# A change to a kernel

A Trainium2 kernel in raw Bass. Each change is traced through the code before it is run; then its result is given, and at the end why.

## The inputs

From the reference program:

~~~python
kernel_name = 'mk_adaln_d2_jaxref_r4_410e2c'
~~~

The reference program's inputs, by name, type and shape:

~~~text
L0_attn_x: float32 [8, 512, 256]
L0_attn_W_qkv: float32 [768, 256]
L0_attn_b_qkv: float32 [768]
L0_attn_W_out: float32 [256, 256]
L0_attn_b_out: float32 [256]
L0_ffn_cn_w1: float32 [256, 256]
L0_ffn_cn_b1: float32 [256]
L0_ffn_cn_w2: float32 [256, 128]
L0_ffn_cn_b2: float32 [128]
L0_ffn_cn_w3: float32 [128, 64]
L0_ffn_cn_b3: float32 [64]
L0_ffn_cn_w4: float32 [64, 1]
L0_ffn_cn_b4: float32 [1]
L0_ffn_gc_w1: float32 [256, 128]
L0_ffn_gc_b1: float32 [128]
L0_ffn_gc_w2: float32 [128, 64]
L0_ffn_gc_b2: float32 [64]
L0_ffn_gc_w3: float32 [64, 1]
L0_ffn_gc_b3: float32 [1]
L0_ffn_adaptive_range: float32 [1]
L0_c: float32 [8, 256]
L0_wmod: float32 [256, 1536]
L1_attn_W_qkv: float32 [3072, 256]
L1_attn_W_out: float32 [256, 512]
L1_ffn_gate_w: float32 [8, 256]
L1_ffn_w1: float32 [8, 256, 1024]
L1_ffn_w2: float32 [8, 1024, 256]
L1_c: float32 [8, 256]
L1_wmod: float32 [256, 1536]
~~~

## The kernel

This version passes the check below. Parts that the changes do not touch are left out, as marked.

~~~python
import concourse.bass as bass
from concourse import mybir
F32 = mybir.dt.float32
BF16 = mybir.dt.bfloat16
I32 = mybir.dt.int32
ALU = mybir.AluOpType
ACT = mybir.ActivationFunctionType
AX = mybir.AxisListType
P = 128
B, T, D = 8, 512, 256
NT = T // P
KC = D // P
EPS = 1e-5
H0, HD0, LB = 16, 16, 64
NBLK = T // LB
NR = P // 32
# ... lines 17 to 28 stand in the diff
ROWS = [[GA], [GA, GB]]
GROUPS = [(0, 6), (6, 2)]
GROUP_ROWS = [slice(0, 6 * E), slice(64, 64 + 2 * E)]
def block0_chunks(b):
    yield [("x0", b, 0)]
    yield []
    yield [("norm", b, 0)]
    yield []
    yield [("ga0_load", b, 0), ("feat", b, 0)]
    for c in range(KC):
        yield [("kq", b, c)]
    for half in range(2):
        yield [("v", b, half)]
    for n in range(NBLK + 3):
        if n < NBLK:
            yield [("sc0", b, n)]
        if 0 <= n - 1 < NBLK:
            yield [("tp0", b, n - 1)]
        if 0 <= n - 2 < NBLK:
            yield [("pv0", b, n - 2)]
        if 0 <= n - 3 < NBLK:
            yield [("fold0", b, n - 3)]
    for pair in range(NT // 2):
        yield [("out0", b, pair)]
    yield [("norm", b, 1)]
    yield []
    yield [("feat", b, 1)]
    for i in range(3):
        yield [("gc", b, i)]
    for cycle in range(CYCLES):
        yield [("cn1", b, cycle)]
        yield [("cn2", b, cycle)]
        yield [("cn3", b, cycle)]
        yield [("cn4", b, cycle)]
        yield []
    yield [("gate0", b, 0)]
    yield [("fin0", b, 0), ("norm", b, 2)]
# ... lines 66 to 96 stand in the diff
        yield [("out1", b, pair)]
    yield [("norm_t", b, 0)]
    yield []
    yield [("feat_t", b, 0)]
    yield [("gate", b, 0)]
    yield [("probs", b, 0)]
NTAIL = 8
def choose_chunks(group):
    yield []
    for i in range(CAP // 8):
        yield [("top", group, i)]
    yield [("rank", group, 0)]
    yield [("pos", group, 0)]
NCHOOSE = 19
def experts_chunks(pair, first):
    yield [("e_load", pair, 0), ("pick", pair, 0)]
    if first:
        yield [("e_weights", pair, 1)]
    yield [("gather", pair, 0), ("turn_e", pair, 0), ("pick", pair, 1)]
    for u in range(NG):
        yield [("hidden", pair, u)]
        steps = []
        if u == 2:
            steps.append(("split", pair, 1))
        if u == E + 2 and pair + 1 < B // 2:
            steps.append(("split", pair + 1, 0))
        if u + 1 < NG:
            steps.append(("gather", pair, u + 1))
        yield steps
        steps = []
        if u > 0:
            steps.append(("scatter", pair, u - 1))
        if u + 1 < NG:
            steps.append(("turn_e", pair, u + 1))
        if u + 2 < NG:
            steps.append(("pick", pair, u + 2))
        if u - 1 == E - 1:
            steps.append(("store", pair, 0))
# ... lines 135 to 152 stand in the diff
                else:
                    order += chunk
    while live:
        for x in list(live):
            chunk = next(x[0], None)
            if chunk is None:
# ... lines 159 to 164 stand in the diff
    first = [c for c in block0_chunks(0)][4:]
    beside = [[("silu", 1, 0)], [("cols", 1, 0)], [("rows", 1, 0)], [("w1_load", 0, 0)]]
    for chunk in first:
        order += chunk
        if beside:
            order += beside.pop(0)
# ... lines 171 to 209 stand in the diff
            at[step, b, n, i] = bank, had[bank]
    return at, had
class Arena:
    def __init__(self, nc, at, end):
        self.nc, self.at, self.end = nc, (at + 31) // 32 * 32, end
# ... lines 215 to 227 left out
        self.xn = sb(name + "_xn", [P, NT, D])
class Constants:
# ... lines 230 to 237 stand in the diff
        self.parity = sb("parity", [P, 2])
        self.group = sb("group", [P, P // HD0])
        self.sign = sb("sign", [P, 1])
# ... lines 241 to 248 left out
        self.th = sb(n + "th", [P, KC, B])
        self.sil = sb(n + "sil", [P, KC, B])
        self.size = sb(n + "size", [P, B, NMOD])
        self.rows = sb(n + "rows", [B, len(ROWS[layer]) * D])
# ... lines 253 to 268 left out
        self.b1 = sb("cb1", [P, KC])
# ... lines 270 to 289 left out
        self.mx = [sb(f"mx0{i}", [P, NR * KC]) for i in range(2)]
        self.s = [sb(f"s0{i}", [P, NR, KC, LB]) for i in range(2)]
        self.pT = [sb(f"pT0{i}", [P, NR, P]) for i in range(2)]
        self.ri = [sb(f"ri0{i}", [P, NR, KC]) for i in range(2)]
        self.o = [sb(f"o0{i}", [P, KC, NR, 2, HD0]) for i in range(2)]
        self.sum = sb("sum0", [P, KC])
# ... lines 296 to 301 left out
class Block1:
    def __init__(self, sb):
# ... lines 304 to 309 left out
        self.oT = sb("oT1", [P, NHP, T])
# ... lines 311 to 313 left out
        self.rows = sb("rows", [96 + E, T])
        self.prT = self.rows[96:96 + E, :]
        self.top = sb("top8", [GROUP_ROWS[1].stop, 8])
        self.pos = sb("pos", [P, NT, B * E])
        self.attention_at = sb.at
        self.wqkv = sb("wqkv1", [P, KC, 6 * CH1])
# ... lines 320 to 335 stand in the diff
        self.n_early = (early.end - early.at - 3 * 4 * NT * D) // (4 * (KC * F + FC * D))
        for e in range(E):
            sb = early if e < self.n_early else late
            self.w1.append(sb(f"ew1{e}", [P, KC, F]))
            self.w2.append(sb(f"ew2{e}", [P, FC, D]))
        sb = late
# ... lines 342 to 344 left out
        self.probs = [place(f"probs{i}", [P, 3, NT, E], BF16) for i, place in enumerate(places)]
# ... lines 346 to 350 left out
        self.gate = [sb(f"gate{i}", [P, 1]) for i in range(2)]
# ... lines 352 to 355 left out
        self.h2 = [place(f"h2{i}", [P, D]) for i, place in enumerate(places)]
SEMAPHORES = [
    "const_pool", "const_dve", "w0_in", "w1_in", "setup_dve", "setup_pool",
# ... lines 359 to 365 stand in the diff
    "parts", "scattered", "y_temp", "y", "out_done",
]
class Kit:
    def __init__(self, nc, d):
        self.nc, self.d = nc, d
        self.order = all_steps()
        self.at, self.had = psum_places(self.order)
        self.sem = {n: nc.alloc_semaphore(n) for n in SEMAPHORES}
        self.full = [nc.alloc_semaphore(f"full{i}") for i in range(8)]
        self.drained = [nc.alloc_semaphore(f"drained{i}") for i in range(8)]
        self.expert_in = [nc.alloc_semaphore(f"expert{e}_in") for e in range(E)]
        self.banks = [nc.alloc_psum_tensor(f"bank{i}", [P, 512], F32) for i in range(8)]
        end = nc.sbuf_usable_end
        low = Arena(nc, nc.sbuf_base, end)
        self.const = Constants(low)
        mod_keep = low
# ... lines 382 to 387 stand in the diff
        setup = Arena(nc, self.b1.setup_at, middle)
# ... lines 389 to 391 left out
def off(j):
# ... lines 393 to 399 stand in the diff
    te.wait_ge(s["const_pool"], N_POOL_CONST)
    te.wait_ge(s["const_dve"], 1)
    for step, b, n in k.order:
# ... lines 403 to 567 left out
        elif step == "fin0":
            te.wait_ge(s["h_gated"], KC * (b + 1))
            for pair in range(NT // 2):
                i, nth = at[step, b, n, pair]
                te.wait_ge(drained[i], nth - 1)
                for h in range(2):
                    t = 2 * pair + h
                    for c in range(KC):
                        mm = te.transpose(banks[i][:, h * D + c * P:h * D + (c + 1) * P],
                                          b0.hT[:, c, t * P:(t + 1) * P], c_.ident[:, :])
                mm.then_inc(full[i], 1)
        elif step == "vc":
            if n == 0:
                if b == 0:
                    te.wait_ge(s["w1_in"], 48)
                for c in range(KC):
                    i, nth = at["feat", b, 2, c]
                    te.wait_ge(drained[i], nth)
            i, nth = at[step, b, n, 0]
            te.wait_ge(drained[i], nth - 1)
            for kk in range(KC):
                mm = te.matmul(banks[i][:, :], b1.hT[:, kk, n * P:(n + 1) * P],
                               b1.wqkv[:, kk, 5 * CH1:6 * CH1], start=(kk == 0), stop=(kk == KC - 1))
            mm.then_inc(full[i], 1)
        elif step == "proj":
            hp, j = n
            i, nth = at[step, b, n, 0]
            te.wait_ge(drained[i], nth - 1)
            for kk in range(KC):
                mm = te.matmul(banks[i][:, :], b1.wqkv[:, kk, j * CH1 + hp * P:j * CH1 + (hp + 1) * P],
# ... lines 598 to 672 stand in the diff
                t = 2 * n + h
                for kk in range(NHP):
                    mm = te.matmul(banks[i][:, h * D:(h + 1) * D], b1.oT[:, kk, t * P:(t + 1) * P], b1.wout[:, kk, :],
# ... lines 676 to 705 left out
        elif step == "pos":
            rows, w = GROUP_ROWS[b], GROUPS[b][1] * E
# ... lines 708 to 710 left out
            for t in range(NT):
                mm = te.transpose(banks[i][:, t * w:(t + 1) * w], b1.rows[rows, t * P:(t + 1) * P],
# ... lines 713 to 721 stand in the diff
            g = b * NG + n
            which, e = n // E, n % E
# ... lines 724 to 726 left out
            if e == 0:
                te.wait_ge(s["split"], 8 * (2 * b + which + 1))
            tokens, probs, pick = ex.tokens[which], ex.probs[which], ex.pick[n % 2]
# ... lines 730 to 772 left out
        elif step == "scatter":
            g, e, which = b * NG + n, n % E, n // E
# ... lines 775 to 777 left out
            if e == 0 and b > 0:
                te.wait_ge(s["y_temp"], 2 * (2 * (b - 1) + which + 1))
            for t in range(NT):
                acc = banks[2 * which + t // 2]
                for part in range(3):
                    mm = te.matmul(acc[:, t % 2 * D:(t % 2 + 1) * D], ex.spread[n % 2][:, t * P:(t + 1) * P],
                                   ex.h2parts[n % 2][:, part, :], start=(e == 0 and t % 2 == 0 and part == 0),
                                   stop=(e == E - 1 and t % 2 == 1 and part == 2), skip_group_check=True)
            mm.then_inc(s["scattered"], 1)
N_W0 = 21
# ... lines 788 to 794 stand in the diff
            a.activation(k.mod[b].th[:, :, :], k.mod[b].cT[:, :, :], ACT.Tanh, scale=0.5).then_inc(s["mod_th"], 1)
# ... lines 796 to 824 left out
        elif step == "feat":
            shift, scale = ((SA, CA), (SB, CB), (SA, CA))[n]
# ... lines 827 to 872 left out
        elif step == "fold0":
            i, nth = at[step, b, n, 0]
            a.wait_ge(full[i], nth)
            for c in range(KC):
                done = a.activation(b0.aT[:, c, n * LB:(n + 1) * LB], banks[i][:, c * LB:(c + 1) * LB], ACT.Identity,
                                    bias=b0.bv[:, c:c + 1])
# ... lines 879 to 897 left out
        elif step == "cn2":
            i, nth = at[step, b, n, 0]
            a.wait_ge(full[i], nth)
            a.activation(b0.a2[:, :], banks[i][:, :], ACT.Gelu, bias=b0.b2[:, :]).then_inc(drained[i], 1)
        elif step == "cn3":
            i, nth = at[step, b, n, 0]
            a.wait_ge(full[i], nth)
            a.activation(b0.a3[:, :], banks[i][0:64, :], ACT.Gelu, bias=b0.b3[:, :]).then_inc(drained[i], 1)
        elif step == "cn4":
            i, nth = at[step, b, n, 0]
            a.wait_ge(full[i], nth)
            a.activation(b0.tf[:, :], banks[i][:, :], ACT.Tanh, bias=b0.b4[:, :], scale=0.5).then_inc(drained[i], 1)
        elif step == "vc":
            i, nth = at[step, b, n, 0]
            a.wait_ge(full[i], nth)
            a.copy(b1.vc[:, n, :], banks[i][:, :]).then_inc(drained[i], 1)
        elif step == "proj":
# ... lines 915 to 947 stand in the diff
                i, nth = at[step, b, n, c]
                a.wait_ge(full[i], nth)
                a.activation(b1.hTt[:, c, :], banks[i][:, :], ACT.Identity, bias=cols[:, b, SB + c:SB + c + 1],
                             scale=cols[:, b, CB + c:CB + c + 1]).then_inc(drained[i], 1)
        elif step == "gate":
            i, nth = at[step, b, n, 0]
            a.wait_ge(drained[i], nth)
            a.activation(b1.pr[:, b, :, :], b1.pr[:, b, :, :], ACT.Exp).then_inc(s["gate_exp"], 1)
# ... lines 956 to 972 left out
def vector_engine(k):
    v, s, c_, b0, b1, ex, at = k.nc.vector, k.sem, k.const, k.b0, k.b1, k.ex, k.at
    full, drained, banks = k.full, k.drained, k.banks
# ... lines 976 to 992 left out
    for step, b, n in k.order:
# ... lines 994 to 1143 left out
        elif step == "cn4":
# ... lines 1145 to 1152 left out
            v.tensor_tensor(b0.a1[:, 1, :], b0.tf[:, :], b0.hT[:, 0, :], ALU.mult).then_inc(s["cycle"], 1)
            v.wait_ge(s["cycle"], 3 * c + 3)
            v.tensor_tensor(b0.hT[:, 0, :], b0.hT[:, 0, :], b0.a1[:, 0, :], ALU.add).then_inc(s["h_next"], 1)
            v.tensor_tensor(b0.hT[:, 1, :], b0.hT[:, 1, :], b0.a1[:, 1, :], ALU.subtract).then_inc(s["h_next"], 1)
# ... lines 1157 to 1162 left out
        elif step == "fin0":
            for pair in range(NT // 2):
                i, nth = at[step, b, n, pair]
                v.wait_ge(full[i], nth)
# ... lines 1167 to 1221 stand in the diff
                v.wait_ge(s["x1_in"], 16 * (b + 1))
# ... lines 1223 to 1228 left out
            v.tensor_tensor(b1.tmp, banks[i][:, :].rearrange("p (i n) -> p i n", i=2),
                            b1.ga[:, :].unsqueeze(1).to_broadcast([P, 2, D]), ALU.mult).then_inc(drained[i], 1)
            v.wait_ge(drained[i], nth)
            xt = b1.x[:, 2 * n:2 * n + 2, :]
            v.tensor_tensor(xt, xt, b1.tmp, ALU.add).then_inc(s["x2_mid"], 1)
# ... lines 1234 to 1257 left out
        elif step == "top":
            rows, left, top = b1.rows[GROUP_ROWS[b], :], ex.left[GROUP_ROWS[b], :], b1.top[GROUP_ROWS[b], :]
# ... lines 1260 to 1271 left out
        elif step == "rank":
            rows, left = b1.rows[GROUP_ROWS[b], :], ex.left[GROUP_ROWS[b], :]
# ... lines 1274 to 1276 left out
            v.tensor_tensor_scan(rows, left, left, 0.0, ALU.add, ALU.max).then_inc(s["rank"], 1)
            v.wait_ge(s["rank"], 4 * b + 2)
            v.tensor_tensor(rows, rows, left, ALU.mult).then_inc(s["rank"], 1)
            v.wait_ge(s["rank"], 4 * b + 3)
            v.tensor_scalar(rows, rows, -1.0, None, ALU.add).then_inc(s["rank"], 1)
        elif step == "pos":
            first, nb = GROUPS[b]
            i, nth = at[step, b, n, 0]
            v.wait_ge(full[i], nth)
# ... lines 1286 to 1293 stand in the diff
            v.wait_ge(s["probs_ready"], batch + 1)
            if batch >= 2:
                i, nth = at["gather", b - 1, n * E + E - 1, 0]
                v.wait_ge(full[i], nth)
            rest = ex.rest
            for parts, start, left in ((ex.tokens[n], ex.stage, ex.stage), (ex.probs[n], b1.pr[:, batch, :, :], rest)):
                for h in range(2):
                    src = start if h == 0 else left
                    v.tensor_copy(parts[:, h, :, :], src[:, :, :]).then_inc(s["split"], 1)
                    n_split += 1
                    v.wait_ge(s["split"], n_split)
                    out = parts[:, 2, :, :] if h else left[:, :, :]
                    v.tensor_tensor(out, src[:, :, :], parts[:, h, :, :], ALU.subtract).then_inc(s["split"], 1)
# ... lines 1307 to 1309 left out
        elif step == "pick":
            g = b * NG + n
            which, e = n // E, n % E
            batch = 2 * b + which
            if b == 0 or (b == 3 and e == 0):
                group = 0 if batch < GROUPS[1][0] else 1
# ... lines 1316 to 1363 left out
        elif step == "store":
# ... lines 1365 to 1375 left out
            v.tensor_tensor(ex.x[:, :, :], ex.x[:, :, :], ex.stage[:, :, :], ALU.add).then_inc(s["y"], 1)
def pool_engine(k):
    g, s, c_, b0, b1, ex, at = k.nc.gpsimd, k.sem, k.const, k.b0, k.b1, k.ex, k.at
    full, drained = k.full, k.drained
    done = s["const_pool"]
    def select(out, compare, fill, base, step, n, mult, nth):
        g.wait_ge(done, nth)
        g.affine_select(out=out, in_=out, compare_op=compare, fill=fill, base=base, pattern=[[step, n]],
# ... lines 1384 to 1402 stand in the diff
    def inverse_root(norm, mv, rstd, nth):
        g.wait_ge(mv, NT * nth)
        g.tensor_scalar(norm.rstd[:, :], norm.mv[:, :, 1], EPS, None, ALU.add).then_inc(rstd, 1)
        g.wait_ge(rstd, 2 * nth - 1)
        g.tensor_tensor(norm.rstd[:, :], norm.rstd[:, :], c_.power[:, :], ALU.pow).then_inc(rstd, 1)
    for step, b, n in k.order:
        if step == "x0" and b == 0:
            g.memset(b0.v[:, :, :, :], 0.0)
            g.memset(b0.k[:, :, :, :, :], 0.0)
            for o in b0.o:
                last = g.memset(o[:, :, :, :, :], 0.0)
            last.then_inc(s["setup_pool"], 1)
        elif step == "norm":
            inverse_root(b0.norm, s["mv"], s["rstd"], 3 * b + n + 1)
# ... lines 1417 to 1436 stand in the diff
            i, nth = at[step, b, n, 0]
# ... lines 1438 to 1446 left out
def sync_engine(k):
    sp, s, d, b0, b1, ex, at = k.nc.sync, k.sem, k.d, k.b0, k.b1, k.ex, k.at
    full, drained = k.full, k.drained
# ... lines 1450 to 1457 left out
    for step, b, n in k.order:
# ... lines 1459 to 1501 left out
        elif step == "probs":
            i, nth = at[step, b, n, 0]
            sp.wait_ge(drained[i], nth)
            group = 0 if b < GROUPS[1][0] else 1
            row = GROUP_ROWS[group].start + (b - GROUPS[group][0]) * E
            sp.dma_start(b1.rows[row:row + E, :], b1.prT).then_inc(s["rows_in"], 16)
        elif step == "e_weights" and n == 0:
            i, nth = at["feat", B - 1, 2, KC - 1]
            sp.wait_ge(full[i], nth)
            sp.wait_ge(s["x1_out"], 16 * B)
            sp.wait_ge(s["xn"], 3 * NT * B)
            load_weights(range(ex.n_early))
        elif step == "e_first":
# ... lines 1515 to 1522 stand in the diff
            first = 2 * b
            if b == 0:
                sp.wait_ge(s["split"], 8)
# ... lines 1526 to 1530 left out
            else:
                sp.wait_ge(s["y"], first)
                sp.wait_ge(s["split"], 8 * (first + 1))
# ... lines 1534 to 1580 left out
~~~

## The check

Each version is built for the chip and then run in the instruction-level simulator with its race detector on. The run must end, and the outputs must be finite and agree with the reference within bounds. A version can fail by a data race, a semaphore race, a deadlock, NaN or inf, wrong values, a read of memory that it has not written, or a refusal by the build. The simulator fills memory that was never written with NaN and refuses most reads of bytes that still belong to an earlier tile. The race detector takes semaphore waits and drains, with what follows from them, as order. Queue order serves between TensorE's matmuls and transposes, except in the row-tile case below; on another engine it does not order a compute instruction's write after an earlier compute instruction's read, whatever the distance. It also counts as data races, when nothing orders them, two engines on one PSUM bank and 32-partition quadrant, reads included; two matmuls from different row tiles of one tiling mode into one bank and quadrant; and two Pool instructions in which different Q7 cores both read or both write the same 16 partitions, the cores being counted from each operand's start partition. A wait on an engine's compute instruction covers its earlier compute instructions. Most reads of SBUF or PSUM bytes last written under another tensor's name are refused, padding included.

## Change 1, to the kernel above

~~~diff
--- before.py
+++ after.py
@@ -17,12 +17,12 @@
 H1, HD1 = 8, 64
 NHP = H1 // 2
 CH1 = H1 * HD1
-NU = H1 * NT
+NU = NHP * NT
 E, F = 8, 1024
 FC = F // P
 CAP = 2 * T // E
 NG = 2 * E
-NEG = -1e30
+BIG = 1e30
 CYCLES = 3
 SA, CA, GA, SB, CB, GB = (KC * i for i in range(6))
 NMOD = 6 * KC
@@ -66,31 +66,42 @@
     yield []
     yield [("feat", b, 2)]
 N0 = 69
+def turn_end(b):
+    yield True, 0.5, [("weigh", b, NU - 1), ("attend", b, NU - 2)]
+    yield True, 0.9, [("turn", b, NU - 1)]
+    yield True, 1.0, [("attend", b, NU - 1), ("o_out", b, NHP - 1)]
+def look_chunks(b, hp):
+    for j in range(NT):
+        yield j == NT - 1, 1.5, [("look", b, (hp, j)), ("term", b, (hp, j))]
 def attention_chunks(b):
+    last = list(turn_end(b - 1))
+    for j in range(5):
+        if b > 0 and j in (1, 2, 4):
+            yield last[j // 2]
+        yield True, 1.7, [("proj", b, (0, j))]
     for t in range(NT):
-        yield "V", [("vc", b, t)]
-    for j in range(5):
-        yield "P", [("proj", b, (0, j))]
-    for j in range(NT):
-        yield "L", [("look", b, (0, j))]
-    for u in range(NU + 3):
-        hd, i = u // NT, u % NT
-        if u < NU:
-            yield "S", [("scores", b, u)]
-        if u < NU and hd % 2 == 0 and hd // 2 + 1 < NHP:
-            for j in [[0, 1], [2], [3], [4]][i]:
-                yield "P", [("proj", b, (hd // 2 + 1, j))]
-        if 0 <= u - 2 < NU:
-            yield "T", [("turn", b, u - 2)]
-        if hd + 1 < H1:
-            yield "L", [("look", b, (hd + 1, i))]
-        steps = []
-        if u % (2 * NT) == 3 and u > 2 * NT:
-            steps.append(("turn_out", b, u // (2 * NT) - 1))
-        if 0 <= u - 3 < NU:
-            steps.append(("attend", b, u - 3))
-        yield "A", steps
-    yield "A", [("turn_out", b, NHP - 1)]
+        yield True, 1.7, [("vc", b, t)]
+    yield from look_chunks(b, 0)
+    for n in range(NU):
+        hp, t = n // NT, n % NT
+        steps = [("weigh", b, n - 1)] if n >= 1 else []
+        yield True, (0.5, 1.4, 2.7, 4.4)[t], steps + [("su", b, n)]
+        if n >= 2:
+            steps = [("attend", b, n - 2)]
+            if n % NT == 1:
+                steps.append(("o_out", b, hp - 1))
+            yield True, 0.3 + 0.25 * ((n - 2) % NT), steps
+        if t == NT - 1 and hp + 1 < NHP:
+            for chunk in look_chunks(b, hp + 1):
+                yield False, chunk[1], chunk[2]
+        yield True, 0.5 + 0.2 * t, [("sc", b, n)]
+        if hp + 1 < NHP:
+            for j in [[0, 1], [2, 3], [4], []][t]:
+                yield True, 1.7, [("proj", b, (hp + 1, j))]
+        if n >= 1:
+            yield True, 0.25 + 0.25 * ((n - 1) % NT), [("turn", b, n - 1)]
+    if b == B - 1:
+        yield from turn_end(b)
 def tail_chunks(b):
     yield [("x1_load", b, 0)]
     for pair in range(NT // 2):
@@ -135,18 +146,18 @@
         yield steps
         yield [("output", pair, u)]
     yield [("scatter", pair, NG - 1), ("store", pair, 1)]
-WEIGHT = {"V": 1.4, "P": 1.4}
-NATT = 24 * WEIGHT["P"] + 128
 NMOE = 66
-def interleave(order, main, total, *others):
-    live = [[g, n, span, beside, 0] for g, n, span, beside in others]
-    done = -0.8
-    for kind, steps in main:
+def interleave(order, main, *others):
+    main = list(main)
+    total = sum(weight for _, weight, _ in main)
+    live = [[g, n, span, 0] for g, n, span in others]
+    done = 0.0
+    for free, weight, steps in main:
         order += steps
-        done += WEIGHT.get(kind, 1)
+        done += weight
         for x in list(live):
-            while x in live and kind in x[3] and x[4] / x[1] * x[2] * total < done:
-                x[4] += 1
+            while x in live and free and x[3] / x[1] * x[2] * total < done:
+                x[3] += 1
                 chunk = next(x[0], None)
                 if chunk is None:
                     live.remove(x)
@@ -159,6 +170,10 @@
                 live.remove(x)
             else:
                 order += chunk
+def late(n, chunks):
+    for _ in range(n):
+        yield []
+    yield from chunks
 def all_steps():
     order = [("mod_load", 0, 0), ("x0", 0, 0), ("mod_load", 1, 0), ("silu", 0, 0), ("w0_load", 0, 0), ("norm", 0, 0),
              ("cols", 0, 0), ("rows", 0, 0), ("setup0", 0, 0)]
@@ -171,39 +186,45 @@
     for b in range(B):
         others = []
         if b + 1 < B:
-            others.append((block0_chunks(b + 1), N0, 0.9, "VPSA"))
+            others.append((block0_chunks(b + 1), N0, 0.9))
         if b:
-            others.append((tail_chunks(b - 1), NTAIL, 0.43, "VLA"))
+            others.append((late(6, tail_chunks(b - 1)), 6 + NTAIL, 0.6))
         if b == B - 1:
             order += [("e_weights", 0, 0), ("e_first", 0, 0)]
-            others.append((iter([[], [], [], [("split", 0, 0)]]), 4, 0.2, "VLA"))
-            others.append((choose_chunks(0), NCHOOSE, 0.9, "VLA"))
-        interleave(order, attention_chunks(b), NATT, *others)
+            others.append((iter([[], [], [], [("split", 0, 0)]]), 4, 0.2))
+            others.append((choose_chunks(0), NCHOOSE, 0.9))
+        interleave(order, attention_chunks(b), *others)
     def last_choice():
         yield from tail_chunks(B - 1)
         yield from choose_chunks(1)
     order.append(("e_begin", 0, 0))
-    interleave(order, (("M", c) for c in experts_chunks(0, True)), NMOE, (last_choice(), NTAIL + NCHOOSE, 0.6, "M"))
+    interleave(order, ((True, 1.0, c) for c in experts_chunks(0, True)), (last_choice(), NTAIL + NCHOOSE, 0.6))
     for pair in range(1, B // 2):
         for chunk in experts_chunks(pair, False):
             order += chunk
     return order
 PRODUCTS = {"feat": KC, "kq": 2, "v": 1, "sc0": 1, "tp0": 1, "pv0": 1, "fold0": 1, "out0": 1, "gc": 1, "cn1": KC,
-            "cn2": 1, "cn3": 1, "cn4": 1, "fin0": NT // 2, "vc": 1, "proj": 1, "look": 2, "scores": 2, "turn": 1,
-            "turn_out": 1, "out1": 1, "feat_t": KC, "gate": 1, "probs": 1, "pos": 1, "gather": 1, "turn_e": 1,
+            "cn2": 1, "cn3": 1, "cn4": 1, "fin0": NT // 2, "vc": 1, "proj": 1, "look": 2, "term": 2, "sc": 2,
+            "out1": 1, "feat_t": KC, "gate": 1, "probs": 1, "pos": 1, "gather": 1, "turn_e": 1,
             "hidden": 2, "output": 1, "cols": 1}
-BLOCK0 = {"feat", "kq", "v", "sc0", "tp0", "pv0", "fold0", "out0", "gc", "cn1", "cn2", "cn3", "cn4", "fin0"}
+def products(step, b, n):
+    if step == "rows":
+        return len(ROWS[b])
+    if step in ("su", "turn"):
+        return banks_of(n % NT)
+    return PRODUCTS.get(step, 0)
+def banks_of(t):
+    return 1 if t < 2 else 2
+def place_of(t, h):
+    return (0, h * (t + 1) * P) if t < 2 else (h, 0)
 def psum_places(order):
     at, had = {}, [0] * 8
     turn = {}
     experts = False
     for step, b, n in order:
         experts = experts or step == "e_begin"
-        for i in range(len(ROWS[b]) if step == "rows" else PRODUCTS.get(step, 0)):
-            if step in BLOCK0:
-                banks = (0, 1, 2) if b == 0 else (0, 1)
-            else:
-                banks = (4, 5, 6, 7) if experts else (3, 4, 5, 6, 7)
+        for i in range(products(step, b, n)):
+            banks = (4, 5, 6, 7) if experts else (0, 1, 3, 4, 5, 6, 7)
             turn[banks] = turn.get(banks, -1) + 1
             bank = banks[turn[banks] % len(banks)]
             had[bank] += 1
@@ -230,8 +251,7 @@
     def __init__(self, sb):
         self.ident = sb("ident", [P, P])
         self.identb = sb("identb", [P, P], BF16)
-        self.negL = sb("negL", [P, P], BF16)
-        self.negS = sb("negS", [P, P], BF16)
+        self.above = sb("above", [P, P], BF16)
         self.fold = sb("fold", [P, LB])
         self.iota_i = sb("iota_i", [P, P], I32)
         self.iota = sb("iota", [P, P])
@@ -320,16 +340,17 @@
         self.hT = sb("hT1", [P, KC, T])
         self.vc = sb("vc1", [P, NT, CH1])
         self.setup_at = sb.at
-        self.f = [[sb(f"f1{i}{j}", [P, T]) for j in range(5)] for i in range(2)]
+        self.qu, self.ku, self.vu = (sb(n + "1", [P, T]) for n in ("qu", "ku", "vu"))
+        self.qc, self.kc = ([sb(f"{n}1{i}", [P, T]) for i in range(2)] for n in ("qc", "kc"))
         w = P * NT * (NT + 1) // 2
-        self.look = [sb(f"look{i}", [P, w]) for i in range(2)]
-        self.term = [sb(f"term{i}", [P, w]) for i in range(2)]
-        self.th = [sb(f"th1{i}", [P, T]) for i in range(2)]
-        self.s = [sb(f"s1{i}", [P, T]) for i in range(3)]
-        self.pT = [sb(f"pT1{i}", [P, T]) for i in range(2)]
-        self.mx = [sb(f"mx1{i}", [P, 2]) for i in range(4)]
-        self.o = [sb(f"o1{i}", [P, NT, P]) for i in range(2)]
-        self.sums = [sb(f"sums{i}", [P, 2 * NT]) for i in range(2)]
+        self.look = sb("look", [P, 2, w])
+        self.term = sb("term", [P, 2, w])
+        self.th = [sb(f"th1{i}", [P, 2, T]) for i in range(2)]
+        self.s = [sb(f"s1{i}", [P, 2, T]) for i in range(2)]
+        self.pT = sb("pT1", [P, 2, T])
+        self.mn = [sb(f"mn1{i}", [P, 2]) for i in range(2)]
+        self.sums = [sb(f"sums{i}", [P, 2]) for i in range(2)]
+        self.ri = [sb(f"ri1{i}", [P, 2]) for i in range(2)]
 class Experts:
     def __init__(self, early, late):
         self.w1, self.w2 = [], []
@@ -359,7 +380,7 @@
     "c_in0", "c_in1", "wm_in0", "wm_in1", "mod_th", "mod_sil", "mod_col", "mod_row", "rows_out0", "rows_out1",
     "x0_in", "ga0_in", "x1_out", "stats", "mv", "rstd", "xn", "mx0", "exp0", "ri0", "x0_mid", "gf_base", "cycle",
     "h_next", "h_gated", "xf",
-    "look_ready", "th", "mx", "exp", "attended", "sums", "o",
+    "look_half", "look_ready", "th", "exp", "inverse", "weighted", "attended", "o",
     "x1_in", "ga1_in", "x2_mid", "x2_out", "xn_out", "stats_t", "mv_t", "rstd_t", "xn_t", "gate_step", "gate_exp",
     "probs_ready", "rows_in", "top", "left", "rank",
     "xn_in", "gb_in", "x2_in", "split", "picked", "xin_ready", "gate_ready", "spread_ready", "h1_ready", "h2_ready",
@@ -382,6 +403,7 @@
         keep_at = low.at
         low.at += 2 * 4 * B * NMOD
         self.b1 = Block1(low)
+        low.at += 4 * T * 2
         middle = low.at
         self.b0 = Block0(low)
         keep = Arena(nc, keep_at, end)
@@ -393,7 +415,8 @@
     return P * j * (j + 1) // 2
 def toff(j):
     return P * (j * NT - j * (j - 1) // 2)
-N_POOL_CONST = 18
+N_POOL_CONST = 16
+HALVES = (slice(0, HD1), slice(HD1, 2 * HD1))
 def tensor_engine(k):
     te, s, c_, b0, b1, ex, at = k.nc.tensor, k.sem, k.const, k.b0, k.b1, k.ex, k.at
     full, drained, banks = k.full, k.drained, k.banks
@@ -598,75 +621,80 @@
                                b1.hT[:, kk, :], start=(kk == 0), stop=(kk == KC - 1))
             mm.then_inc(full[i], 1)
         elif step == "look":
-            hd, j = n
-            rows = slice(64 * (hd % 2), 64 * (hd % 2) + 64)
-            qu, ku, vu, qc, _ = b1.f[hd // 2 % 2]
-            if hd % 2 == 0 and j == 0:
-                i, nth = at["proj", b, (hd // 2, 4), 0]
+            hp, j = n
+            w = (j + 1) * P
+            if j == 0:
+                i, nth = at["proj", b, (hp, 4), 0]
                 te.wait_ge(drained[i], nth)
-            w = (j + 1) * P
-            i, nth = at[step, b, n, 0]
-            te.wait_ge(drained[i], nth - 1)
-            te.matmul(banks[i][:, 0:w], ku[rows, j * P:(j + 1) * P], qu[rows, 0:w], start=True, stop=False)
-            te.matmul(banks[i][:, j * P:w], c_.identb[:, :], c_.negL[:, :], start=False, stop=True
-                      ).then_inc(full[i], 1)
-            w = T - j * P
-            i, nth = at[step, b, n, 1]
-            te.wait_ge(drained[i], nth - 1)
-            te.matmul(banks[i][:, 0:w], vu[rows, j * P:(j + 1) * P], qc[rows, j * P:T], start=True, stop=True
-                      ).then_inc(full[i], 1)
-        elif step == "scores":
-            hd, t = n // NT, n % NT
-            rows = slice(64 * (hd % 2), 64 * (hd % 2) + 64)
-            _, _, _, qc, kc = b1.f[hd // 2 % 2]
-            look, term = b1.look[hd % 2], b1.term[hd % 2]
+            for h, rows in enumerate(HALVES):
+                i, nth = at[step, b, n, h]
+                te.wait_ge(drained[i], nth - 1)
+                te.matmul(banks[i][:, 0:w], b1.ku[rows, j * P:(j + 1) * P], b1.qu[rows, 0:w], start=True, stop=True
+                          ).then_inc(full[i], 1)
+        elif step == "term":
+            hp, j = n
+            for h, rows in enumerate(HALVES):
+                i, nth = at[step, b, n, h]
+                te.wait_ge(drained[i], nth - 1)
+                te.matmul(banks[i][:, 0:T - j * P], b1.vu[rows, j * P:(j + 1) * P], b1.qc[hp % 2][rows, j * P:T],
+                          start=True, stop=True).then_inc(full[i], 1)
+        elif step == "su":
+            hp, t = n // NT, n % NT
+            te.wait_ge(s["look_ready"], 2 * ((b * NHP + hp) * NT + t + 1))
+            for h in range(2):
+                which, col = place_of(t, h)
+                i, nth = at[step, b, n, which]
+                if col == 0:
+                    te.wait_ge(drained[i], nth - 1)
+                for j in range(t, -1, -1):
+                    te.matmul(banks[i][:, col:col + (j + 1) * P],
+                              b1.term[:, h, toff(j) + (t - j) * P:toff(j) + (t - j + 1) * P],
+                              b1.look[:, h, off(j):off(j) + (j + 1) * P], start=(j == t), stop=False)
+                mm = te.matmul(banks[i][:, col + t * P:col + (t + 1) * P], c_.identb[:, :], c_.above[:, :],
+                               start=False, stop=True)
+                if h == 1 or banks_of(t) == 2:
+                    mm.then_inc(full[i], 1)
+        elif step == "sc":
+            hp, t = n // NT, n % NT
             w = (t + 1) * P
-            i, nth = at[step, b, n, 0]
-            te.wait_ge(drained[i], nth - 1)
-            te.wait_ge(s["look_ready"], 2 * (b * NU + n + 1))
-            for j in range(t, -1, -1):
-                mm = te.matmul(banks[i][:, 0:(j + 1) * P], term[:, toff(j) + (t - j) * P:toff(j) + (t - j + 1) * P],
-                               look[:, off(j):off(j) + (j + 1) * P], start=(j == t), stop=(j == 0))
-            mm.then_inc(full[i], 1)
-            i, nth = at[step, b, n, 1]
-            te.wait_ge(drained[i], nth - 1)
-            te.matmul(banks[i][:, 0:w], qc[rows, t * P:(t + 1) * P], kc[rows, 0:w], start=True, stop=False)
-            te.matmul(banks[i][:, t * P:w], c_.identb[:, :], c_.negS[:, :], start=False, stop=True
-                      ).then_inc(full[i], 1)
+            for h, rows in enumerate(HALVES):
+                i, nth = at[step, b, n, h]
+                te.wait_ge(drained[i], nth - 1)
+                te.matmul(banks[i][:, 0:w], b1.qc[hp % 2][rows, t * P:(t + 1) * P], b1.kc[hp % 2][rows, 0:w],
+                          start=True, stop=True).then_inc(full[i], 1)
         elif step == "turn":
-            i, nth = at[step, b, n, 0]
-            te.wait_ge(drained[i], nth - 1)
-            te.wait_ge(s["exp"], b * NU + n + 1)
-            for j in range(n % NT + 1):
-                mm = te.transpose(banks[i][:, j * P:(j + 1) * P], b1.s[(b * NU + n) % 3][:, j * P:(j + 1) * P],
-                                  c_.ident[:, :])
-            mm.then_inc(full[i], 1)
+            t, g = n % NT, b * NU + n
+            for h in range(2):
+                which, col = place_of(t, h)
+                i, nth = at[step, b, n, which]
+                if col == 0:
+                    te.wait_ge(drained[i], nth - 1)
+                te.wait_ge(s["weighted"], 2 * g + h + 1)
+                for j in range(t + 1):
+                    mm = te.transpose(banks[i][:, col + j * P:col + (j + 1) * P],
+                                      b1.s[g % 2][:, h, j * P:(j + 1) * P], c_.ident[:, :])
+                if h == 1 or banks_of(t) == 2:
+                    mm.then_inc(full[i], 1)
         elif step == "attend":
-            hd, t = n // NT, n % NT
-            if b == 0 and n == 0:
-                te.wait_ge(drained[2], k.had[2])
+            hp, t = n // NT, n % NT
             if n == 0:
                 i, nth = at["vc", b, NT - 1, 0]
                 te.wait_ge(drained[i], nth)
-            i, nth = at["turn", b, n, 0]
-            te.wait_ge(drained[i], nth)
-            if t == 0 and b * H1 + hd > 0:
-                te.wait_ge(s["o"], b * H1 + hd)
+            for which in range(banks_of(t)):
+                i, nth = at["turn", b, n, which]
+                te.wait_ge(drained[i], nth)
+            if t == 0 and b * NHP + hp > 0:
+                te.wait_ge(s["o"], b * NHP + hp)
             for j in range(t + 1):
-                mm = te.matmul(banks[2][:, t * HD1:(t + 1) * HD1], b1.pT[n % 2][:, j * P:(j + 1) * P],
-                               b1.vc[:, j, hd * HD1:(hd + 1) * HD1], start=(j == 0), stop=(j == t))
-            mm.then_inc(s["attended"], 1)
-        elif step == "turn_out":
-            i, nth = at[step, b, n, 0]
-            te.wait_ge(drained[i], nth - 1)
-            te.wait_ge(s["o"], b * H1 + 2 * n + 2)
-            for t in range(NT):
-                mm = te.transpose(banks[i][:, t * P:(t + 1) * P], b1.o[n % 2][:, t, :], c_.ident[:, :])
-            mm.then_inc(full[i], 1)
+                for h, rows in enumerate(HALVES):
+                    hd = 2 * hp + h
+                    mm = te.matmul(banks[2][rows, t * P:(t + 1) * P], b1.vc[:, j, hd * HD1:(hd + 1) * HD1],
+                                   b1.pT[:, h, j * P:(j + 1) * P], start=(j == 0), stop=(j == t))
+            if t == NT - 1:
+                mm.then_inc(s["attended"], 1)
         elif step == "out1":
             if n == 0:
-                i, nth = at["turn_out", b, NHP - 1, 0]
-                te.wait_ge(drained[i], nth)
+                te.wait_ge(s["o"], NHP * (b + 1))
             i, nth = at[step, b, n, 0]
             te.wait_ge(drained[i], nth - 1)
             for h in range(2):
@@ -713,9 +741,7 @@
                                   c_.ident[rows, rows])
             mm.then_inc(full[i], 1)
         elif step == "e_begin":
-            i, nth = at["turn_out", B - 1, NHP - 1, 0]
-            te.wait_ge(drained[i], nth)
-            te.wait_ge(s["o"], B * H1)
+            te.wait_ge(s["o"], B * NHP)
             for i in (0, 1, 3):
                 te.wait_ge(drained[i], k.had[i])
         elif step == "gather":
@@ -788,7 +814,7 @@
 def scalar_engine(k):
     a, s, b0, b1, ex, at = k.nc.scalar, k.sem, k.b0, k.b1, k.ex, k.at
     full, drained, banks = k.full, k.drained, k.banks
-    scales = [HD1 ** -0.5, 1.0, 1.0, HD1 ** -0.5, 2.0]
+    scales = [HD1 ** -0.5, 1.0, 0.5, HD1 ** -0.5, -1.0]
     for step, b, n in k.order:
         if step == "silu":
             a.wait_ge(s[f"c_in{b}"], 16)
@@ -915,33 +941,46 @@
             hp, j = n
             i, nth = at[step, b, n, 0]
             a.wait_ge(full[i], nth)
-            a.mul(b1.f[hp % 2][j][:, :], banks[i][:, :], scales[j]).then_inc(drained[i], 1)
+            out = (b1.qu, b1.ku, b1.vu, b1.qc[hp % 2], b1.kc[hp % 2])[j]
+            a.mul(out[:, :], banks[i][:, :], scales[j]).then_inc(drained[i], 1)
         elif step == "look":
-            hd, j = n
+            hp, j = n
             w = (j + 1) * P
-            i, nth = at[step, b, n, 0]
-            a.wait_ge(full[i], nth)
-            a.activation(b1.look[hd % 2][:, off(j):off(j) + w], banks[i][:, 0:w], ACT.Tanh, scale=0.5
-                         ).then_inc(drained[i], 1)
-        elif step == "scores":
-            hd, t = n // NT, n % NT
+            for h in range(2):
+                i, nth = at[step, b, n, h]
+                a.wait_ge(full[i], nth)
+                a.activation(b1.look[:, h, off(j):off(j) + w], banks[i][:, 0:w], ACT.Tanh, scale=0.5
+                             ).then_inc(drained[i], 1)
+        elif step == "su":
+            hp, t = n // NT, n % NT
             g = b * NU + n
             w = (t + 1) * P
-            i, nth = at[step, b, n, 0]
-            a.wait_ge(full[i], nth)
+            th = b1.th[g % 2]
             if g >= 2:
-                j, old = at["scores", (g - 2) // NU, (g - 2) % NU, 1]
-                a.wait_ge(drained[j], old)
-            a.activation(b1.th[g % 2][:, 0:w], banks[i][:, 0:w], ACT.Tanh, scale=0.5).then_inc(s["th"], 1)
-            a.wait_ge(s["mx"], g + 1)
-            if t == 0 and b * H1 + hd >= 2:
-                a.wait_ge(s["o"], b * H1 + hd - 1)
-            a.activation(b1.s[g % 3][:, 0:w], b1.s[g % 3][:, 0:w], ACT.Exp, bias=b1.mx[g % 4][:, 1:2], scale=0.5,
-                         accum_out=b1.sums[hd % 2][:, t:t + 1]).then_inc(s["exp"], 1)
-        elif step == "turn_out":
-            i, nth = at[step, b, n, 0]
-            a.wait_ge(full[i], nth)
-            a.copy(b1.oT[:, n, :], banks[i][:, :]).then_inc(drained[i], 1)
+                for h in range(2):
+                    j, old = at["sc", (g - 2) // NU, (g - 2) % NU, h]
+                    a.wait_ge(drained[j], old)
+            if banks_of(t) == 1:
+                i, nth = at[step, b, n, 0]
+                a.wait_ge(full[i], nth)
+                a.activation(th[:, :, 0:w], banks[i][:, 0:2 * w].rearrange("p (h w) -> p h w", h=2), ACT.Tanh
+                             ).then_inc(s["th"], 2)
+            else:
+                for h in range(2):
+                    i, nth = at[step, b, n, h]
+                    a.wait_ge(full[i], nth)
+                    a.activation(th[:, h, 0:w], banks[i][:, 0:w], ACT.Tanh).then_inc(s["th"], 1)
+        elif step == "sc":
+            t, g = n % NT, b * NU + n
+            w = (t + 1) * P
+            for h in range(2):
+                i, nth = at[step, b, n, h]
+                a.wait_ge(drained[i], nth)
+                a.activation(b1.s[g % 2][:, h, 0:w], b1.s[g % 2][:, h, 0:w], ACT.Exp, bias=b1.mn[g % 2][:, h:h + 1],
+                             scale=-1.0, accum_out=b1.sums[g % 2][:, h:h + 1]).then_inc(s["exp"], 1)
+        elif step == "o_out":
+            a.wait_ge(s["attended"], b * NHP + n + 1)
+            a.copy(b1.oT[:, n, :], banks[2][:, :]).then_inc(s["o"], 1)
         elif step == "feat_t":
             cols = k.mod[1].cols
             for c in range(KC):
@@ -1167,55 +1206,61 @@
                 xt = b0.x[:, 2 * pair:2 * pair + 2, :]
                 v.tensor_tensor(xt, xt, banks[i][:, :].rearrange("p (i n) -> p i n", i=2), ALU.add
                                 ).then_inc(drained[i], 1)
-        elif step == "look":
-            hd, j = n
+        elif step == "term":
+            hp, j = n
             w = T - j * P
-            i, nth = at[step, b, n, 1]
-            v.wait_ge(full[i], nth)
-            v.tensor_copy(b1.term[hd % 2][:, toff(j):toff(j) + w], banks[i][:, 0:w]).then_inc(drained[i], 1)
-        elif step == "scores":
-            hd, t = n // NT, n % NT
+            for h in range(2):
+                i, nth = at[step, b, n, h]
+                v.wait_ge(full[i], nth)
+                v.tensor_copy(b1.term[:, h, toff(j):toff(j) + w], banks[i][:, 0:w]).then_inc(drained[i], 1)
+        elif step == "su":
+            t, g = n % NT, b * NU + n
+            w = (t + 1) * P
+            th = b1.th[g % 2]
+            if banks_of(t) == 1:
+                i, nth = at[step, b, n, 0]
+                v.wait_ge(s["th"], 2 * g + 2)
+                v.scalar_tensor_tensor(out=th[:, :, 0:w], in0=th[:, :, 0:w], scalar=1.0,
+                                       in1=banks[i][:, 0:2 * w].rearrange("p (h w) -> p h w", h=2), op0=ALU.add,
+                                       op1=ALU.mult).then_inc(drained[i], 1)
+            else:
+                for h in range(2):
+                    i, nth = at[step, b, n, h]
+                    v.wait_ge(s["th"], 2 * g + h + 1)
+                    v.scalar_tensor_tensor(out=th[:, h, 0:w], in0=th[:, h, 0:w], scalar=1.0, in1=banks[i][:, 0:w],
+                                           op0=ALU.add, op1=ALU.mult).then_inc(drained[i], 1)
+        elif step == "sc":
+            t, g = n % NT, b * NU + n
+            w = (t + 1) * P
+            for which in range(banks_of(t)):
+                i, nth = at["su", b, n, which]
+                v.wait_ge(drained[i], nth)
+            if g >= 2:
+                for which in range(banks_of((g - 2) % NT)):
+                    j, old = at["turn", (g - 2) // NU, (g - 2) % NU, which]
+                    v.wait_ge(full[j], old)
+            for h in range(2):
+                i, nth = at[step, b, n, h]
+                v.wait_ge(full[i], nth)
+                v.tensor_tensor_reduce(b1.s[g % 2][:, h, 0:w], banks[i][:, 0:w], b1.th[g % 2][:, h, 0:w], 1.0, 3e38,
+                                       ALU.add, ALU.min, b1.mn[g % 2][:, h:h + 1]).then_inc(drained[i], 1)
+        elif step == "weigh":
             g = b * NU + n
+            v.wait_ge(s["exp"], 2 * (g + 1))
+            v.reciprocal(b1.ri[g % 2][:, :], b1.sums[g % 2][:, :]).then_inc(s["inverse"], 1)
+        elif step == "turn":
+            t, g = n % NT, b * NU + n
             w = (t + 1) * P
-            th, sc, mx = b1.th[g % 2], b1.s[g % 3], b1.mx[g % 4]
-            i, nth = at[step, b, n, 0]
-            v.wait_ge(full[i], nth)
-            v.wait_ge(s["th"], g + 1)
-            v.scalar_tensor_tensor(out=th[:, 0:w], in0=th[:, 0:w], scalar=1.0, in1=banks[i][:, 0:w], op0=ALU.add,
-                                   op1=ALU.mult).then_inc(drained[i], 1)
-            v.wait_ge(drained[i], nth)
-            i, nth = at[step, b, n, 1]
-            v.wait_ge(full[i], nth)
-            if g >= 3:
-                j, old = at["turn", (g - 3) // NU, (g - 3) % NU, 0]
-                v.wait_ge(full[j], old)
-            v.tensor_tensor_reduce(sc[:, 0:w], banks[i][:, 0:w], th[:, 0:w], 1.0, -3e38, ALU.subtract, ALU.max,
-                                   mx[:, 0:1]).then_inc(drained[i], 1)
-            v.wait_ge(drained[i], nth)
-            v.tensor_scalar(mx[:, 1:2], mx[:, 0:1], -0.5, None, ALU.mult).then_inc(s["mx"], 1)
-        elif step == "turn":
-            g = b * NU + n
-            w = (n % NT + 1) * P
-            i, nth = at[step, b, n, 0]
-            v.wait_ge(full[i], nth)
-            if g >= 2:
-                v.wait_ge(s["attended"], g - 1)
-            v.tensor_copy(b1.pT[n % 2][:, 0:w], banks[i][:, 0:w]).then_inc(drained[i], 1)
-        elif step == "attend" and n % NT == NT - 1:
-            hd = n // NT
-            h = b * H1 + hd
-            sums, o = b1.sums[hd % 2], b1.o[hd // 2 % 2]
-            v.wait_ge(s["exp"], b * NU + n + 1)
-            v.reciprocal(sums[:, NT:2 * NT], sums[:, 0:NT]).then_inc(s["sums"], 1)
-            v.wait_ge(s["attended"], b * NU + n + 1)
-            v.wait_ge(s["sums"], h + 1)
-            if hd % 2 == 0 and h >= 4:
-                j, old = at["turn_out", (h - 4) // H1, (h - 4) % H1 // 2, 0]
-                v.wait_ge(full[j], old)
-            v.tensor_tensor(o[:, :, hd % 2 * HD1:(hd % 2 + 1) * HD1],
-                            banks[2][:, 0:NT * HD1].rearrange("p (t e) -> p t e", t=NT),
-                            sums[:, NT:2 * NT].unsqueeze(2).to_broadcast([P, NT, HD1]), ALU.mult
-                            ).then_inc(s["o"], 1)
+            if banks_of(t) == 1:
+                i, nth = at[step, b, n, 0]
+                v.wait_ge(full[i], nth)
+                v.tensor_copy(b1.pT[:, :, 0:w], banks[i][:, 0:2 * w].rearrange("p (h w) -> p h w", h=2)
+                              ).then_inc(drained[i], 1)
+            else:
+                for h in range(2):
+                    i, nth = at[step, b, n, h]
+                    v.wait_ge(full[i], nth)
+                    v.tensor_copy(b1.pT[:, h, 0:w], banks[i][:, 0:w]).then_inc(drained[i], 1)
         elif step == "out1":
             if n == 0:
                 v.wait_ge(s["ga1_in"], 16 * (b + 1))
@@ -1286,8 +1331,7 @@
             v.tensor_copy(b1.pos[:, :, first * E:(first + nb) * E],
                           banks[i][:, 0:NT * nb * E].rearrange("p (t n) -> p t n", t=NT)).then_inc(drained[i], 1)
         elif step == "e_begin":
-            i, nth = at["turn_out", B - 1, NHP - 1, 0]
-            v.wait_ge(drained[i], nth)
+            v.wait_ge(s["o"], B * NHP)
         elif step == "split":
             batch = 2 * b + n
             v.wait_ge(s["xn_in"], 16 * (batch + 1))
@@ -1384,19 +1428,17 @@
                         channel_multiplier=mult).then_inc(done, 1)
     g.memset(c_.ident[:, :], 0.0).then_inc(done, 1)
     select(c_.ident[:, :], ALU.not_equal, 1.0, 0, -1, P, 1, 1)
-    g.memset(c_.negL[:, :], 0.0).then_inc(done, 1)
-    select(c_.negL[:, :], ALU.is_gt, NEG, 0, -1, P, 1, 3)
-    g.memset(c_.negS[:, :], 0.0).then_inc(done, 1)
-    select(c_.negS[:, :], ALU.is_ge, NEG, 0, -1, P, 1, 5)
+    g.memset(c_.above[:, :], 0.0).then_inc(done, 1)
+    select(c_.above[:, :], ALU.is_ge, BIG, 0, -1, P, 1, 3)
     g.memset(c_.fold[:, :], 0.0).then_inc(done, 1)
-    select(c_.fold[:, :], ALU.not_equal, 1.0, 0, -1, LB, 1, 7)
-    select(c_.fold[:, :], ALU.not_equal, 1.0, -LB, -1, LB, 1, 8)
+    select(c_.fold[:, :], ALU.not_equal, 1.0, 0, -1, LB, 1, 5)
+    select(c_.fold[:, :], ALU.not_equal, 1.0, -LB, -1, LB, 1, 6)
     g.iota(c_.iota_i[:, :], pattern=[[1, P]], base=0, channel_multiplier=0).then_inc(done, 1)
     g.memset(c_.group[:, :], float(HD0) ** -0.5).then_inc(done, 1)
-    select(c_.group[:, :], ALU.is_ge, 0.0, 0, -HD0, P // HD0, 1, 11)
-    select(c_.group[:, :], ALU.is_ge, 0.0, HD0 - 1, HD0, P // HD0, -1, 12)
+    select(c_.group[:, :], ALU.is_ge, 0.0, 0, -HD0, P // HD0, 1, 9)
+    select(c_.group[:, :], ALU.is_ge, 0.0, HD0 - 1, HD0, P // HD0, -1, 10)
     g.memset(c_.sign[:, :], 1.0).then_inc(done, 1)
-    select(c_.sign[:, :], ALU.is_ge, -1.0, P // 2 - 1, 0, 1, -1, 14)
+    select(c_.sign[:, :], ALU.is_ge, -1.0, P // 2 - 1, 0, 1, -1, 12)
     g.memset(c_.ones[:, :], 1.0).then_inc(done, 1)
     g.memset(c_.power[:, :], -0.5).then_inc(done, 2)
     g.wait_ge(done, N_POOL_CONST)
@@ -1417,20 +1459,33 @@
         elif step == "norm_t":
             inverse_root(b1.norm, s["mv_t"], s["rstd_t"], b + 1)
         elif step == "look":
-            hd, j = n
-            look, term = b1.look[hd % 2], b1.term[hd % 2]
-            dst = look[:, off(j):off(j) + (j + 1) * P]
-            i, nth = at[step, b, n, 0]
-            g.wait_ge(drained[i], nth)
-            g.tensor_scalar(dst, dst, 0.5, 0.5, ALU.mult, ALU.add).then_inc(s["look_ready"], 1)
-            i, nth = at[step, b, n, 1]
-            g.wait_ge(drained[i], nth)
-            diagonal = term[:, toff(j):toff(j) + P]
-            g.affine_select(out=diagonal, in_=diagonal, compare_op=ALU.is_ge, fill=0.0, base=0, pattern=[[1, P]],
-                            channel_multiplier=-1).then_inc(s["look_ready"], 1)
+            hp, j = n
+            dst = b1.look[:, :, off(j):off(j) + (j + 1) * P]
+            for h in range(2):
+                i, nth = at[step, b, n, h]
+                g.wait_ge(drained[i], nth)
+            g.tensor_scalar(dst, dst, 0.5, 0.5, ALU.mult, ALU.add).then_inc(s["look_half"], 1)
+            g.wait_ge(s["look_half"], (b * NHP + hp) * NT + j + 1)
+            diagonal = b1.look[:, :, off(j) + j * P:off(j) + (j + 1) * P]
+            g.affine_select(out=diagonal, in_=diagonal, compare_op=ALU.is_gt, fill=0.0, base=0,
+                            pattern=[[0, 2], [-1, P]], channel_multiplier=1).then_inc(s["look_ready"], 1)
+        elif step == "term":
+            hp, j = n
+            for h in range(2):
+                i, nth = at[step, b, n, h]
+                g.wait_ge(drained[i], nth)
+            diagonal = b1.term[:, :, toff(j):toff(j) + P]
+            g.affine_select(out=diagonal, in_=diagonal, compare_op=ALU.is_ge, fill=0.0, base=0,
+                            pattern=[[0, 2], [1, P]], channel_multiplier=-1).then_inc(s["look_ready"], 1)
+        elif step == "weigh":
+            u = b * NU + n
+            w = (n % NT + 1) * P
+            g.wait_ge(s["inverse"], u + 1)
+            for h in range(2):
+                part = b1.s[u % 2][:, h, 0:w]
+                g.tensor_scalar(part, part, b1.ri[u % 2][:, h:h + 1], None, ALU.mult).then_inc(s["weighted"], 1)
         elif step == "e_begin":
-            i, nth = at["turn_out", B - 1, NHP - 1, 0]
-            g.wait_ge(drained[i], nth)
+            g.wait_ge(s["o"], B * NHP)
         elif step == "output" and not (b == B // 2 - 1 and n == NG - 1):
             u = b * NG + n
             h2, parts = ex.h2[n % 2], ex.h2parts[n % 2]
@@ -1515,8 +1570,7 @@
             sp.wait_ge(s["xn_out"], 16)
             sp.dma_start(ex.stage[:, :, :], rows_of("xn", 0)).then_inc(s["xn_in"], 16)
         elif step == "e_begin":
-            i, nth = at["turn_out", B - 1, NHP - 1, 0]
-            sp.wait_ge(drained[i], nth)
+            sp.wait_ge(s["o"], B * NHP)
         elif step == "e_weights":
             load_weights(range(ex.n_early, E))
         elif step == "e_load":
~~~

### Trace

1. The hunks, in order.
 - Constants: `NU = NHP * NT` = 16; `NEG` becomes `BIG`.
 - `attention_chunks`: units are now head pairs. It yields `proj (0, j)` first, with `turn_end(b - 1)` among them, then `vc`, then look/term.
 - `interleave`: weights and a free flag; `late` delays the tail.
 - `psum_places`: banks 0,1,3..7 for all before `e_begin`; `su` and `turn` take one or two places.
 - Constants class: `above` replaces `negL`, `negS`.
 - Block1: single `qu/ku/vu`, `look`, `term`, `pT`; double `qc/kc`, `th`, `s`, `mn`, `sums`, `ri`; `low.at += 4 * T * 2`.
 - Semaphores `look_half`, `inverse`, `weighted` are new; `mx`, `sums` go.
 - PE, ACT, DVE and Pool branches are rewritten for look, term, su, sc, weigh, turn, attend, o_out; `e_begin` waits on `o`.

2. Space in Block1. Old: f 20480 B, look and term 20480, th 4096, s 6144, pT 4096, o 4096, about 59392 plus small. New: 7 x 2048 = 14336, look and term 2 x 10240 = 20480, th 8192, s 8192, pT 4096, about 55296, plus the added 4096, again 59392. The small vectors change by tens of bytes. No growth of note.

3. Arithmetic. `vu` is scaled by 0.5, so su is halved; `Tanh` without scale gives tanh(x/2), and (tanh + 1) * x/2 is silu(x). `kc` carries -1, so s = silu - qk, and exp(mn - s) with the minimum is the stable softmax. `above` keeps 0 where p - i >= 0 and puts 1e30 where the key is later than the query. Its silu is 2e30, finite, below the 3e38 seed, and exp gives 0. The look select keeps p > i as `negL` did. Values close.

4. The `su` group. For t = 1, h = 0: start on columns 0:256, then 0:128, then the mask on 128:256. h = 1 starts at column 256 of the same bank and clears bits there, but h = 0 has issued its last matmul. No partial sum is lost. For `attend`, h = 0 and h = 1 open groups together in bank 2, on partitions 0-63 and 64-127. The Trainium skill's PSUM page holds groups in different quadrants independent. Both use K = 128, so one row tile. Closed.

5. Row tiles in look, term and sc. Halves 0:64 and 64:128 are different row tiles, but each h has its own place, adjacent in a rotation of seven, and reuse waits on `drained[i], nth - 1`. Closed.

6. Buffer reuse in the new pipeline. Iteration n issues weigh(n-1), su(n), attend(n-2), sc(n), turn(n-1).
 - `s[g % 2]`: DVE at sc(g) waits `full` of turn(g-2), which followed `weighted`, `inverse` and `exp`. This also frees `mn` and `ri`.
 - `sums`: exp(g) waits `drained` of sc(g), after DVE's reciprocal(g-2).
 - `th`: ACT waits both `drained` of sc(g-2).
 - `pT`: the copy of turn(n-1) waits its `full`, and attend(n-2) precedes it on PE, where completion is in order.
 - `look`, `term`: look(hp+1, 0) is issued after su(hp, 3), and the writers wait its `full`.
 - Bank 2: attend at t = 0 waits `o >= b * NHP + hp`; n = 6 follows o_out 0 at n = 5.
 All close.

7. Counts. `look_ready` gains one from look and one from term for each j, so su(0, t) waits 2(t+1): 2, 4, 6, 8. `th` gains 2 per unit either way; g = 0 waits 2, g = 2 waits 5 and 6. Each place of su and turn gets one `drained`. Pool constants: 2 + 2 + 3 + 1 + 3 + 2 + 1 + 2 = 16, equal to `N_POOL_CONST`. The nth values 1, 3, 5, 6, 9, 10, 12 match the number of increments before each. No cycle is seen: every wait names a step earlier in the order.

8. What went with the moved block? Formerly `vc` opened the attention of a batch. In the tensor engine `vc` with n == 0 holds two waits: `te.wait_ge(s["w1_in"], 48)` for b == 0, and `te.wait_ge(drained[i], nth)` for `at["feat", b, 2, c]`. They guard `b1.wqkv` and `b1.hT`. Neither branch is in the diff. The new order yields `("proj", b, (0, 0))` before any `vc`.

9. Does `proj` wait on its own? Its printed lines are `hp, j = n`, `i, nth = at[step, b, n, 0]`, `te.wait_ge(drained[i], nth - 1)`, then matmuls reading `b1.wqkv[:, kk, ...]` and `b1.hT[:, kk, :]`. There is no wait on `w1_in` or on the feat places.

10. Could the bank wait cover it for b = 0? `first` ends with `[("feat", 0, 2)]`, and the four `beside` entries are spent on the first chunks. The first step of `interleave` is then proj (0, (0, 0)). Counting allocations back from it: feat 2 (places -1, -2), fin0 2 (-3, -4), cn4 (-5), cn3 (-6), cn2 (-7). With seven banks the wait is for cn2's drain, an ACT instruction before feat(0, 2). It says nothing about the feat drains that mark `hT` ready. PE's own feat products come before those writes, so PE issue order cannot help.

11. So on PE, feat(0, 2) finishes its two products and the next instruction is a matmul reading `b1.hT`, while the evacuation into `hT` has yet to run. Nothing orders that write against this read. The first five proj steps are all ahead of the `vc` wait. In proj (0, 1) the bank wait is on cn3, (0, 2) on cn4, (0, 3) and (0, 4) on fin0's places: still none on feat. The `wqkv` load also lacks its wait in the printed `vc`-then-`proj` pair; whether an omitted line waits on `w1_in` earlier is not visible, but the `hT` fault does not need it.

12. Other batches. For b >= 1, block 0 of that batch ends at 0.9 of the previous attention, and later turns wait through `weighted`, `inverse` and `exp` on ACT, which probably order the feat drains. The failure is at b = 0.

13. `oT`: o_out 0 of the next batch comes at weight about 58 of about 137, and the second `out1` at about 47, so the PE read precedes attend and ACT's wait on `attended` covers it. `hT`: feat(b+1, 2) comes near 121, the last proj near 106. Both close.

14. Forecast. The certain fault is proj (0, (0, 0)) reading `b1.hT` unordered with the feat evacuation, probably beside an unwaited weight load. The detector should name a data race. A NaN or never-written read from the same matmul is the next possibility, as `hT` has no earlier batch's data. No build refusal or deadlock was found to come first.

Verdict before the run: it fails with a data race (chance of passing: 4 in 100).

### Result

The version failed with a data race.

~~~text
RaceCondition: Single-core race (core 0)
READ(wqkv1_75) without proper synchronization with prior op WRITE(wqkv1_75) that updates w1_in to 16, but this READ only waited on w1_in >= 0. The prior op is SDMA packets on HWDGE queue of SP (qSPDynamicHW) engines 0,1,2,3,4,5,6,7,8,9,10,11,12,13,14,15 (#8 on engine 0).
Prior Instruction I-214 :  SP DMACopy wait:S[full4]>=2 out=[dt.float32@wqkv1_75_set:[[6144, 128], [3072, 2], [1, 3072]]] in=[dt.float32@w_qkv1_set:[[3072, 128], [393216, 2], [1, 3072]]] queue=qSPDynamicHW mode=Copy oob_is_err=True cce_op=AluOpType.bypass single_packet=False ant_dge_precooked=True  update:S[w1_in]+=16
Current Instruction I-12634 :  PE Matmult wait:S[drained1]>=10 out=[dt.float32@bank1_set:[[512, 128], [1, 512]]] in=[dt.float32@hT1_76_set:[[1024, 128], [1, 512]], dt.float32@wqkv1_75_set:[[6144, 128], [1, 128]]] start_tensor_calc=True stop_tensor_calc=False tile_size=(128, 128) tile_position=(0, 0) 
~~~

## Trying a fix

Steps 8, 9 and 11 found it: I-12634 is `proj`'s first matmul, with only `drained1>=10`, while SP's I-214 fills `wqkv1_75` under `w1_in`. Its `hT1_76` operand has the same gap, so a repair needs both waits before `proj` (0, 0), now the first reader.

~~~diff
--- before.py
+++ after.py
@@ -601,10 +601,4 @@
                 mm.then_inc(full[i], 1)
         elif step == "vc":
-            if n == 0:
-                if b == 0:
-                    te.wait_ge(s["w1_in"], 48)
-                for c in range(KC):
-                    i, nth = at["feat", b, 2, c]
-                    te.wait_ge(drained[i], nth)
             i, nth = at[step, b, n, 0]
             te.wait_ge(drained[i], nth - 1)
@@ -615,4 +609,10 @@
         elif step == "proj":
             hp, j = n
+            if n == (0, 0):
+                if b == 0:
+                    te.wait_ge(s["w1_in"], 48)
+                for c in range(KC):
+                    i, nth = at["feat", b, 2, c]
+                    te.wait_ge(drained[i], nth)
             i, nth = at[step, b, n, 0]
             te.wait_ge(drained[i], nth - 1)
~~~

Both waits now stand before the first reader of `b1.wqkv` and `b1.hT` in every batch, and `vc` follows it on the same engine. The feat steps and `w1_load` come earlier in the order, so no cycle is expected. No count and no buffer size changes. What remains is a second fault in the rewritten attention or in left-out lines that the first race hid; the printed waits recounted give none. Chance of passing: 77 in 100.

The patched version passed the check.

The run confirms that the two moved waits clear the reported race and that no second fault stops the check. It does not test the hunks apart, so the `hT1_76` wait is not proven separately, and the patched version was not run on a chip. The patch cures the fault: `proj` (0, 0) needs both waits. It gives up no part of the change, and the printed code shows no other place to mend.

## Why change 1 failed

The rule comes from the Trainium skill's DMA page: only the full semaphore increment shows that the data has landed. In the earlier kernel all `vc` steps came before `proj`, so PE passed both waits first.

On a chip an early read may take old bytes, though the load may have landed by then. The engines run independently, and PE can also read `b1.hT` before ScalarE evacuates feat. So a chip can be harmed.

The trace in hindsight. The forecast was right. Steps 8 to 10 decided it. The message's pair is the `wqkv1` load, which step 11 left open and step 14 called probable; `w1_in >= 0` settles that no omitted line waits. The `hT` race follows from the code but was not the pair reported, and the patched version orders it too.

False: step 7, "every wait names a step earlier in the order": ACT's `sc` waits on DVE's drain of the same step. Step 13, "about 58 of about 137": `o_out` 0 comes at about 60 of 134. Its "47" is about 52, since the second `out1` falls due at 46 among `look` chunks that are not free, "121" is about 118 and "106" about 102; both orders still hold. Step 12 is not false, only unfinished at "probably": ACT's later `exp` increments cover the earlier feat evacuation, and a later `turn` on PE waits for them through `inverse` and `weighted`.

To carry over. When steps are reordered in a shared order, find one-time waits tucked into a step's first trip (here `if n == 0` in `vc`) and check that this step is still the first on its engine to use the guarded buffers, or that another wait covers the earlier use.
